# A change to a kernel

A Trainium2 kernel in raw Bass. Each change is traced through the code before it is run; then its result is given, and at the end why.

## The inputs

From the reference program:

~~~python
kernel_name = 'mk_macaron_d1_jaxref_r8_1ba0fc'
_drawn_inputs = setup_inputs
def setup_inputs(seed: int=0):
    np.random.seed(seed)
    _w = jnp.asarray
    def _L0_attn_setup():
        import jax, jax.numpy as jnp
        import numpy as np
        DIM = 128
        HEADS = 16
        DIM_HEAD = 64
        INNER = HEADS * DIM_HEAD
        EPS = 1e-10
        def safe_softmax(s):
            m = jnp.max(s, axis=-1, keepdims=True)
            e = jnp.exp(s - m)
            return e / (jnp.sum(e, axis=-1, keepdims=True) + EPS)
        key = jax.random.key(seed)
        ks = jax.random.split(key, 6)
        B, N = (4, 256)
        x = jax.random.normal(ks[0], (B, N, DIM), dtype=jnp.float32)
        s_in = 1.0 / np.sqrt(DIM)
        s_inner = 1.0 / np.sqrt(INNER)
        Wq = jax.random.uniform(ks[1], (INNER, DIM), jnp.float32, -s_in, s_in)
        Wk = jax.random.uniform(ks[2], (INNER, DIM), jnp.float32, -s_in, s_in)
        Wv = jax.random.uniform(ks[3], (INNER, DIM), jnp.float32, -s_in, s_in)
        Wo = jax.random.uniform(ks[4], (DIM, INNER), jnp.float32, -s_inner, s_inner)
        bo = jax.random.uniform(ks[5], (DIM,), jnp.float32, -s_inner, s_inner)
        return {'x': x, 'Wq': Wq, 'Wk': Wk, 'Wv': Wv, 'Wo': Wo, 'bo': bo}
    _L0_attn_in = _L0_attn_setup()
    def _L0_ffn_setup():
        import jax, jax.numpy as jnp
        import numpy as np
        TOP_K = 8
        key = jax.random.key(seed)
        k0, k1, k2, k3, k4 = jax.random.split(key, 5)
        B, S, D, E, F = (4, 256, 128, 64, 96)
        scale = 0.02
        return {'hidden_states': jax.random.normal(k0, (B, S, D), dtype=jnp.float32), 'gate_w': jax.random.normal(k1, (E, D), dtype=jnp.float32) * scale, 'gate_proj': jax.random.normal(k2, (E, D, F), dtype=jnp.float32) * scale, 'up_proj': jax.random.normal(k3, (E, D, F), dtype=jnp.float32) * scale, 'down_proj': jax.random.normal(k4, (E, F, D), dtype=jnp.float32) * scale}
    _L0_ffn_in = _L0_ffn_setup()
    _d = {'L0_attn_x': _L0_attn_in['x'], 'L0_attn_Wq': _L0_attn_in['Wq'], 'L0_attn_Wk': _L0_attn_in['Wk'], 'L0_attn_Wv': _L0_attn_in['Wv'], 'L0_attn_Wo': _L0_attn_in['Wo'], 'L0_attn_bo': _L0_attn_in['bo'], 'L0_ffn_gate_w': _L0_ffn_in['gate_w'], 'L0_ffn_gate_proj': _L0_ffn_in['gate_proj'], 'L0_ffn_up_proj': _L0_ffn_in['up_proj'], 'L0_ffn_down_proj': _L0_ffn_in['down_proj']}
    _x0 = _d['L0_attn_x']
    _d['L0_attn_x'] = jax.random.normal(jax.random.fold_in(jax.random.key(seed), 1), (16, 256, 128), dtype=_x0.dtype)
    del _x0
    return _d
def setup_inputs(seed=0):
    import zlib
    import numpy as np
    out = dict(_drawn_inputs(seed))
    spreads = {}
    factors = {'L0_attn_Wq': 4.633,
     'L0_attn_Wk': 4.598,
     'L0_attn_bo': 2.804,
     'L0_ffn_gate_w': 8.0,
     'L0_ffn_gate_proj': 8.0,
     'L0_ffn_up_proj': 8.0,
     'L0_ffn_down_proj': 8.0}
    for name, (base, spread) in spreads.items():
        noise = np.random.default_rng([zlib.crc32(name.encode()), seed]).standard_normal(out[name].shape)
        drawn = base * np.exp(spread * noise) if base else spread * noise
        out[name] = jnp.asarray(drawn.astype(out[name].dtype))
    for name, factor in factors.items():
        out[name] = (out[name] * factor).astype(out[name].dtype)
    return out
~~~

## The kernel

This version passes the check below.

~~~python
import concourse.bass as bass
from concourse import mybir
from contextlib import ExitStack
FP32 = mybir.dt.float32
FP32R = mybir.dt.float32r
ALU = mybir.AluOpType
ACT = mybir.ActivationFunctionType
AX = mybir.AxisListType
P = 128
D = 128
BATCH, SEQ = 16, 256
E, F, TOP_K = 64, 96, 8
HEADS, DH = 16, 64
INNER = HEADS * DH
LN_EPS, SOFTMAX_EPS = 1e-5, 1e-10
TILES = BATCH * SEQ // P
BT = 4
NB = BT * P
BLOCKS = TILES // BT
GE = 4
GROUPS = E // GE
FS = P // GE
CPG = F // FS
CHUNKS = GROUPS * CPG
GW = CPG * P
UNROLL = 2
LAG = 2
PAIR_CHUNKS = UNROLL * CHUNKS
STATS_AT, NORM_AT, TURN_AT, SPLIT_AT, LOGIT_AT, SHIFT_AT = 3, 6, 9, 11, 14, 17
EXP_AT, PROB_AT, TOP_AT, PICK_AT, WEIGHT_AT, WTURN_AT, WCOPY_AT = 19, 22, 25, 28, 31, 34, 36
PAIRS = HEADS // 2
def macaron_block(nc, x, wq, wk, wv, wo, bo, gate_w, gate_proj, up_proj, down_proj, out):
    x_v = x.rearrange("b (p s) d -> p b (s d)", s=2)
    out_v = out.rearrange("b (p s) d -> p b (s d)", s=2)
    ctx = ExitStack()
    with ctx:
        def sb(name, shape, dt=FP32, scope=ctx):
            return scope.enter_context(nc.sbuf_tensor(name, shape, dt))
        def sem(name):
            return ctx.enter_context(nc.semaphore(name))
        gate_hi = sb("gate_hi", [P, GROUPS, GW], FP32R)
        gate_lo = sb("gate_lo", [P, GROUPS, GW], FP32R)
        up_hi = sb("up_hi", [P, GROUPS, GW], FP32R)
        up_lo = sb("up_lo", [P, GROUPS, GW], FP32R)
        xs = sb("xs", [P, TILES + BT, D])
        spread = sb("spread", [P, GROUPS, P], FP32R)
        ident = sb("ident", [P, P])
        rw = sb("rw", [P, E])
        rw_hi = sb("rw_hi", [P, E], FP32R)
        rw_lo = sb("rw_lo", [P, E], FP32R)
        bias_row = sb("bias_row", [1, D])
        ones_row = sb("ones_row", [1, P])
        stats = sb("stats", [P, BT, 6])
        mean_var = sb("mean_var", [P, BT, 2])
        var_eps = sb("var_eps", [P, BT])
        rstd = sb("rstd", [P, BT])
        neg_half = sb("neg_half", [P, BT])
        spare = sb("spare", [P, 1])
        with ExitStack() as ffn_scope:
            def fb(name, shape, dt=FP32):
                return sb(name, shape, dt, ffn_scope)
            down_hi = fb("down_hi", [P, GROUPS, GW], FP32R)
            down_lo = fb("down_lo", [P, GROUPS, GW], FP32R)
            act_buf = fb("act_buf", [P, 3, NB])
            h_hi = fb("h_hi", [P, 2, NB], FP32R)
            h_lo = fb("h_lo", [P, 2, NB], FP32R)
            xnT_hi = fb("xnT_hi", [P, 2, NB], FP32R)
            xnT_lo = fb("xnT_lo", [P, 2, NB], FP32R)
            wT = fb("wT", [P, 2, NB], FP32R)
            rows = fb("rows", [P, BT, D])
            yT = fb("yT", [P, NB])
            probs = fb("probs", [P, BT, E])
            rest = fb("rest", [P, BT, E])
            best = fb("best", [P, BT, TOP_K])
            col = fb("col", [P, 6, BT])
        with ExitStack() as attn_scope:
            def ab(name, shape, dt=FP32):
                return sb(name, shape, dt, attn_scope)
            wq_s = ab("wq_s", [P, INNER])
            wk_s = ab("wk_s", [P, INNER])
            wv_s = ab("wv_s", [P, INNER])
            wo_s = ab("wo_s", [P, PAIRS, D])
            qkT = ab("qkT", [P, PAIRS, 2, SEQ])
            v_s = ab("v_s", [P, 2, INNER])
            prob = ab("prob", [P, 8, 2, SEQ])
            probT = ab("probT", [P, 4, 2, SEQ])
            ctxT = ab("ctxT", [P, PAIRS, SEQ])
            a_rows = ab("a_rows", [P, 2, D])
            a_xnT = ab("a_xnT", [P, SEQ])
            neg_max = ab("neg_max", [P, HEADS, 2])
            row_sum = ab("row_sum", [P, HEADS, 2])
            row_inv = ab("row_inv", [P, HEADS, 2])
        bank = [ctx.enter_context(nc.psum_tensor(f"bank{i}", [P, 512], FP32)) for i in range(8)]
        consts = sem("consts")
        x_in = sem("x_in")
        x_out = sem("x_out")
        small_in = sem("small_in")
        rw_split = sem("rw_split")
        def feed_forward(block, ph, loads):
            def s(name):
                return sem(f"{name}{ph}")
            stage_in = [s(f"stage_in{k}_") for k in range(3)]
            stage_hi, stage_lo = s("stage_hi"), s("stage_lo")
            chain = s("chain")
            var_ready, rstd_ready, xn_ready = s("var_ready"), s("rstd_ready"), s("xn_ready")
            xn_turned, xnT_ready = s("xn_turned"), s("xnT_ready")
            logits_done, shifted, exp_done = s("logits_done"), s("shifted"), s("exp_done")
            weights_ready, weights_turned, wT_ready = s("weights_ready"), s("weights_turned"), s("wT_ready")
            spread_done, gate_done, up_done = s("spread_done"), s("gate_done"), s("up_done")
            silu_done, scaled, h_done = s("silu_done"), s("scaled"), s("h_done")
            hi_done, lo_done, down_done = s("hi_done"), s("lo_done"), s("down_done")
            yT_done, y_turned, x_added = s("yT_done"), s("y_turned"), s("x_added")
            gate_ps, up_ps, w_ps = bank[0:2], bank[2:4], bank[4:6]
            y_ps, aux = bank[6], bank[7]
            LOADS = [(v[:, g, :], hi[:, g, :], lo[:, g, :]) for g in range(GROUPS) for v, hi, lo in loads]
            def positions():
                for c in range(PAIR_CHUNKS + LAG):
                    yield c, c // CHUNKS, c % CHUNKS
            @block.sync
            def _(sp):
                if ph == 0:
                    sp.dma_start(xs[:, 0:BT, :].rearrange("p (b s) d -> p b (s d)", s=2), x_v[:, 0:2, :]).then_inc(x_in, 16)
                for n, (view, _hi, _lo) in enumerate(LOADS):
                    if n >= 3:
                        sp.wait_ge(stage_lo, n - 2)
                    sp.dma_start(act_buf[:, n % 3, 0:GW], view).then_inc(stage_in[n % 3], 16)
                if ph == 1:
                    with sp.Fori(0, BLOCKS) as i:
                        sp.wait_ge(x_added, i + 1)
                        sp.dma_start(out_v[:, bass.ds(2 * i, 2), :],
                                     xs[:, bass.ds(BT * i, BT), :].rearrange("p (b s) d -> p b (s d)", s=2)).then_inc(x_out, 16)
                    sp.wait_ge(x_out, 16 * BLOCKS)
            @block.gpsimd
            def _(pool):
                if ph == 0:
                    nc.gpsimd.memset(ident[:, :], 0.0).then_inc(consts, 1)
                    nc.gpsimd.memset(spread[:, :, :].bitcast(FP32), 0.0).then_inc(consts, 1)
                    nc.gpsimd.memset(neg_half[:, :], -0.5).then_inc(consts, 1)
                    nc.gpsimd.memset(xs[:, TILES:TILES + BT, :], 0.0).then_inc(consts, 1)
                    pool.wait_ge(consts, 4)
                    nc.gpsimd.affine_select(out=ident[:, :], in_=ident[:, :], compare_op=ALU.not_equal, fill=1.0,
                                            base=0, pattern=[[-1, P]], channel_multiplier=1).then_inc(consts, 1)
                    wide = spread[:, :, :].rearrange("p g (i k) -> p (g i) k", k=FS)
                    nc.gpsimd.affine_select(out=wide, in_=wide.bitcast(FP32), compare_op=ALU.not_equal, fill=1.0,
                                            base=0, pattern=[[-1, E], [0, FS]], channel_multiplier=1).then_inc(consts, 1)
                    pool.wait_ge(consts, 6)
                    nc.gpsimd.affine_select(out=wide, in_=wide.bitcast(FP32), compare_op=ALU.not_equal, fill=1.0,
                                            base=-E, pattern=[[-1, E], [0, FS]], channel_multiplier=1).then_inc(consts, 1)
                def rstd_of(count):
                    pool.wait_ge(var_ready, count)
                    nc.gpsimd.tensor_tensor(rstd[:, :], var_eps[:, :], neg_half[:, :], ALU.pow).then_inc(rstd_ready, 1)
                rstd_of(1)
                with pool.Fori(0, BLOCKS // UNROLL) as i:
                    for c, blk, k in positions():
                        if c < PAIR_CHUNKS and k == STATS_AT:
                            rstd_of(i * UNROLL + blk + 2)
                        if c < PAIR_CHUNKS:
                            pool.wait_ge(hi_done, i * PAIR_CHUNKS + c + 1)
                            if c >= 2:
                                pool.wait_ge(down_done, i * PAIR_CHUNKS + c - 1)
                            nc.gpsimd.tensor_tensor(h_lo[:, c % 2, :], act_buf[:, c % 3, :], h_hi[:, c % 2, :].bitcast(FP32),
                                                    ALU.subtract).then_inc(lo_done, 1)
            @block.scalar
            def _(act):
                if ph == 0:
                    act.dma_start(rw[:, :], gate_w).then_inc(small_in, 16)
                    act.dma_start(xs[:, BT:TILES, :].rearrange("p (b s) d -> p b (s d)", s=2), x_v[:, 2:BATCH, :]).then_inc(x_in, 16)
                for n, (_view, hi, _lo) in enumerate(LOADS):
                    act.wait_ge(stage_in[n % 3], 16 * (n // 3 + 1))
                    nc.scalar.activation(hi, act_buf[:, n % 3, 0:GW], ACT.Copy).then_inc(stage_hi, 1)
                def exp_of(count):
                    act.wait_ge(shifted, count)
                    nc.scalar.activation(probs[:, :, :], rest[:, :, :], ACT.Exp).then_inc(exp_done, 1)
                def take_yT(down):
                    act.wait_ge(down_done, down)
                    nc.scalar.activation(yT[:, :], y_ps[:, :], ACT.Copy).then_inc(yT_done, 1)
                exp_of(1)
                with act.Fori(0, BLOCKS // UNROLL) as i:
                    for c, blk, k in positions():
                        if c < PAIR_CHUNKS:
                            act.wait_ge(gate_done, i * PAIR_CHUNKS + c + 1)
                            if c >= 3:
                                act.wait_ge(lo_done, i * PAIR_CHUNKS + c - 2)
                            nc.scalar.activation(act_buf[:, c % 3, :], gate_ps[c % 2][:, :], ACT.Silu).then_inc(silu_done, 1)
                        if 1 <= c <= PAIR_CHUNKS:
                            act.wait_ge(h_done, i * PAIR_CHUNKS + c)
                            if c >= 3:
                                act.wait_ge(down_done, i * PAIR_CHUNKS + c - 2)
                            nc.scalar.activation(h_hi[:, (c - 1) % 2, :], act_buf[:, (c - 1) % 3, :], ACT.Copy).then_inc(hi_done, 1)
                        if c == CHUNKS + LAG:
                            take_yT(i * PAIR_CHUNKS + CHUNKS)
                        if c < PAIR_CHUNKS and k == EXP_AT:
                            exp_of(i * UNROLL + blk + 2)
                    take_yT(i * PAIR_CHUNKS + PAIR_CHUNKS)
            @block.tensor
            def _(pe):
                def split_product(ps, hi, lo, m_hi, m_lo, start, stop):
                    nc.tensor.matmul(ps, hi, m_hi, start=start, stop=False)
                    nc.tensor.matmul(ps, hi, m_lo, start=False, stop=False)
                    return nc.tensor.matmul(ps, lo, m_hi, start=False, stop=stop)
                def turn_rows(ready, count, done):
                    pe.wait_ge(ready, count)
                    for t in range(BT):
                        last = nc.tensor.transpose(aux[:, t * P:(t + 1) * P], rows[:, t, :], ident[:, :])
                    last.then_inc(done, 1)
                def logits(count, slot):
                    pe.wait_ge(xnT_ready, count)
                    for t in range(BT):
                        a, b = t * P, (t + 1) * P
                        last = split_product(aux[:, t * E:(t + 1) * E], xnT_hi[:, slot, a:b], xnT_lo[:, slot, a:b],
                                             rw_hi[:, :], rw_lo[:, :], True, True)
                    last.then_inc(logits_done, 1)
                def turn_y(count, routings):
                    pe.wait_ge(yT_done, count)
                    pe.wait_ge(wT_ready, routings)
                    for t in range(BT):
                        last = nc.tensor.transpose(aux[:, t * P:(t + 1) * P], yT[:, t * P:(t + 1) * P], ident[:, :])
                    last.then_inc(y_turned, 1)
                pe.wait_ge(consts, 7)
                pe.wait_ge(rw_split, 2)
                turn_rows(xn_ready, 1, xn_turned)
                logits(1, 0)
                turn_rows(weights_ready, 2, weights_turned)
                pe.wait_ge(stage_lo, len(LOADS))
                with pe.Fori(0, BLOCKS // UNROLL) as i:
                    for c, blk, k in positions():
                        if c < PAIR_CHUNKS:
                            G, j = k // CPG, k % CPG
                            n = c // CPG
                            if j == 0:
                                if k == 0:
                                    pe.wait_ge(wT_ready, i * UNROLL + blk + 1)
                                if n >= 2:
                                    pe.wait_ge(scaled, i * PAIR_CHUNKS + CPG * (n - 1))
                                nc.tensor.matmul(w_ps[n % 2][:, :], spread[:, G, :], wT[:, blk, :],
                                                 start=True, stop=True).then_inc(spread_done, 1)
                            a, b = j * P, (j + 1) * P
                            if c >= 2:
                                pe.wait_ge(silu_done, i * PAIR_CHUNKS + c - 1)
                            split_product(gate_ps[c % 2][:, :], gate_hi[:, G, a:b], gate_lo[:, G, a:b],
                                          xnT_hi[:, blk, :], xnT_lo[:, blk, :], True, True).then_inc(gate_done, 1)
                            if c >= 2:
                                pe.wait_ge(h_done, i * PAIR_CHUNKS + c - 1)
                            split_product(up_ps[c % 2][:, :], up_hi[:, G, a:b], up_lo[:, G, a:b],
                                          xnT_hi[:, blk, :], xnT_lo[:, blk, :], True, True).then_inc(up_done, 1)
                        if c >= LAG:
                            d = c - LAG
                            kd = d % CHUNKS
                            G, a, b = kd // CPG, (kd % CPG) * P, (kd % CPG + 1) * P
                            pe.wait_ge(lo_done, i * PAIR_CHUNKS + d + 1)
                            if kd == 0 and d > 0:
                                pe.wait_ge(yT_done, i * UNROLL + 1)
                            split_product(y_ps[:, :], down_hi[:, G, a:b], down_lo[:, G, a:b],
                                          h_hi[:, d % 2, :], h_lo[:, d % 2, :], kd == 0, kd == CHUNKS - 1).then_inc(down_done, 1)
                        if c == CHUNKS + LAG:
                            turn_y(i * UNROLL + 1, i * UNROLL + 2)
                        if c < PAIR_CHUNKS:
                            nxt = i * UNROLL + blk + 2
                            if k == TURN_AT:
                                turn_rows(xn_ready, nxt, xn_turned)
                            if k == LOGIT_AT:
                                logits(nxt, 1 - blk)
                            if k == WTURN_AT:
                                turn_rows(weights_ready, 2 * nxt, weights_turned)
                    turn_y(i * UNROLL + 2, i * UNROLL + 3)
            @block.vector
            def _(dve):
                if ph == 0:
                    dve.wait_ge(small_in, 16)
                    nc.vector.tensor_copy(rw_hi[:, :], rw[:, :]).then_inc(rw_split, 1)
                    dve.wait_ge(rw_split, 1)
                    nc.vector.tensor_tensor(rw_lo[:, :], rw[:, :], rw_hi[:, :].bitcast(FP32), ALU.subtract).then_inc(rw_split, 1)
                    dve.wait_ge(x_in, 32)
                    dve.wait_ge(consts, 7)
                CHAIN = 2 + 5 + 7
                def over_experts(a):
                    return a.unsqueeze(2).broadcast_to([P, BT, E])
                def stage(k, tile0, done, nth, slot):
                    def step(ins, n):
                        ins.then_inc(chain, 1)
                        dve.wait_ge(chain, done + n)
                    if k == STATS_AT:
                        for t in range(BT):
                            last = nc.vector.bn_stats(stats[:, t, :], xs[:, bass.ds(tile0 + t, 1), :].rearrange("p a d -> p (a d)"))
                        step(last, 1)
                        nc.vector.memset(spare[:, :], 0.0)
                        for t in range(BT):
                            last = nc.vector.bn_aggr(mean_var[:, t, :], stats[:, t, :])
                        step(last, 2)
                        nc.vector.tensor_scalar(var_eps[:, :], mean_var[:, :, 1], LN_EPS, None, ALU.add).then_inc(var_ready, 1)
                    if k == NORM_AT:
                        dve.wait_ge(rstd_ready, nth)
                        for t in range(BT):
                            last = nc.vector.tensor_scalar(rows[:, t, :], xs[:, bass.ds(tile0 + t, 1), :].rearrange("p a d -> p (a d)"),
                                                           mean_var[:, t, 0:1], rstd[:, t:t + 1], ALU.subtract, ALU.mult)
                        last.then_inc(xn_ready, 1)
                    if k == SPLIT_AT:
                        dve.wait_ge(xn_turned, nth)
                        step(nc.vector.tensor_copy(xnT_hi[:, slot, :], aux[:, :]), 3)
                        nc.vector.tensor_tensor(xnT_lo[:, slot, :], aux[:, :], xnT_hi[:, slot, :].bitcast(FP32),
                                                ALU.subtract).then_inc(xnT_ready, 1)
                    lg = aux[:, 0:BT * E].rearrange("p (t e) -> p t e", e=E)
                    if k == SHIFT_AT:
                        dve.wait_ge(logits_done, nth)
                        step(nc.vector.tensor_reduce(col[:, 0, :], lg, AX.X, ALU.max), 4)
                        nc.vector.tensor_tensor(rest[:, :, :], lg, over_experts(col[:, 0, :]), ALU.subtract).then_inc(shifted, 1)
                    if k == PROB_AT:
                        dve.wait_ge(exp_done, nth)
                        step(nc.vector.tensor_reduce(col[:, 1, :], probs[:, :, :], AX.X, ALU.add), 5)
                        step(nc.vector.reciprocal(col[:, 2, :], col[:, 1, :]), 6)
                        nc.vector.tensor_tensor(probs[:, :, :], probs[:, :, :], over_experts(col[:, 2, :]), ALU.mult).then_inc(chain, 1)
                    if k == TOP_AT:
                        dve.wait_ge(chain, done + 7)
                        nc.vector.memset(spare[:, :], 0.0)
                        for t in range(BT):
                            last = nc.vector.max(best[:, t, :], probs[:, t, :])
                        last.then_inc(chain, 1)
                    if k == PICK_AT:
                        dve.wait_ge(chain, done + 8)
                        nc.vector.memset(spare[:, :], 0.0)
                        for t in range(BT):
                            last = nc.vector.match_replace(rest[:, t, :], best[:, t, :], probs[:, t, :], -1.0)
                        step(last, 9)
                        step(nc.vector.tensor_reduce(col[:, 3, :], best[:, :, :], AX.X, ALU.add), 10)
                        step(nc.vector.reciprocal(col[:, 4, :], col[:, 3, :]), 11)
                    if k == WEIGHT_AT:
                        step(nc.vector.tensor_scalar(col[:, 5, :], col[:, 4, :], -0.5, None, ALU.mult), 12)
                        step(nc.vector.scalar_tensor_tensor(out=rest[:, :, :], in0=rest[:, :, :], scalar=0.0, in1=probs[:, :, :],
                                                            op0=ALU.max, op1=ALU.subtract), 13)
                        nc.vector.tensor_tensor(probs[:, :, :], rest[:, :, :], over_experts(col[:, 5, :]), ALU.mult).then_inc(chain, 1)
                        dve.wait_ge(chain, done + CHAIN)
                        hi = rows[:, :, 0:E].bitcast(FP32R)
                        nc.vector.tensor_copy(hi, probs[:, :, :]).then_inc(weights_ready, 1)
                        dve.wait_ge(weights_ready, 2 * nth - 1)
                        nc.vector.tensor_tensor(rows[:, :, E:2 * E].bitcast(FP32R), probs[:, :, :], rows[:, :, 0:E],
                                                ALU.subtract).then_inc(weights_ready, 1)
                    if k == WCOPY_AT:
                        dve.wait_ge(weights_turned, nth)
                        nc.vector.tensor_copy(wT[:, slot, :], aux[:, :]).then_inc(wT_ready, 1)
                STAGES = (STATS_AT, NORM_AT, SPLIT_AT, SHIFT_AT, PROB_AT, TOP_AT, PICK_AT, WEIGHT_AT, WCOPY_AT)
                def add_y(count, tile0):
                    dve.wait_ge(y_turned, count)
                    here = xs[:, bass.ds(tile0, BT), :]
                    nc.vector.tensor_tensor(here, here, aux[:, :].rearrange("p (t d) -> p t d", d=D), ALU.add).then_inc(x_added, 1)
                def low_part(n):
                    _view, hi, lo = LOADS[n]
                    dve.wait_ge(stage_hi, n + 1)
                    nc.vector.tensor_tensor(lo, act_buf[:, n % 3, 0:GW], hi.bitcast(FP32), ALU.subtract).then_inc(stage_lo, 1)
                for n in range(len(LOADS)):
                    low_part(n)
                for k in STAGES:
                    stage(k, 0, 0, 1, 0)
                with dve.Fori(0, BLOCKS // UNROLL) as i:
                    for c, blk, k in positions():
                        if c < PAIR_CHUNKS:
                            at = i * PAIR_CHUNKS + c + 1
                            G = c // CPG
                            buf = act_buf[:, c % 3, :]
                            dve.wait_ge(silu_done, at)
                            if c % CPG == 0:
                                dve.wait_ge(spread_done, i * (PAIR_CHUNKS // CPG) + G + 1)
                            nc.vector.tensor_tensor(buf, buf, w_ps[G % 2][:, :], ALU.mult).then_inc(scaled, 1)
                            dve.wait_ge(scaled, at)
                            dve.wait_ge(up_done, at)
                            nc.vector.tensor_tensor(buf, buf, up_ps[c % 2][:, :], ALU.mult).then_inc(h_done, 1)
                            if k in STAGES:
                                nth = i * UNROLL + blk + 2
                                stage(k, (i * UNROLL + blk + 1) * BT, (i * UNROLL + blk + 1) * CHAIN, nth, 1 - blk)
                        if c == CHUNKS + LAG:
                            add_y(i * UNROLL + 1, i * UNROLL * BT)
                    add_y(i * UNROLL + 2, (i * UNROLL + 1) * BT)
        def attention(block):
            weights_in, q_scaled = sem("attn_weights_in"), sem("q_scaled")
            chain, var_ready, rstd_ready, xn_ready = sem("a_chain"), sem("a_var_ready"), sem("a_rstd_ready"), sem("a_xn_ready")
            xn_turned, xnT_ready, unit_done = sem("a_xn_turned"), sem("a_xnT_ready"), sem("unit_done")
            unit_taken = sem("unit_taken")
            scores_done, max_done, exp_done, sum_ready, inv_ready, scaled = (
                sem("scores_done"), sem("max_done"), sem("a_exp_done"), sem("sum_ready"), sem("inv_ready"), sem("a_scaled"))
            prob_turned, probT_ready, context_done, ctxT_ready = (sem("prob_turned"), sem("probT_ready"),
                                                                  sem("context_done"), sem("ctxT_ready"))
            out_done, added = sem("out_done"), sem("a_added")
            turn_ps, unit_ps, ctx_ps, out_ps = bank[4:8]
            UNITS = ([("qk", p) for p in range(6)] + [("v", (0, 0)), ("qk", 6), ("v", (1, 0)), ("qk", 7),
                                                       ("v", (0, 1)), ("v", (1, 1))])
            NU = len(UNITS)
            AHEAD = 4
            EXP_AHEAD = 3
            SCALED_AHEAD = 2
            def score_ps(h):
                return bank[h % 4]
            def later(b, h):
                return (b, h) if h < HEADS else (b + 1, h - HEADS)
            @block.sync
            def _(sp):
                for a, b in ((wq_s[:, :], wq), (wk_s[:, :], wk), (wv_s[:, :], wv), (wo_s[:, :, :], wo)):
                    sp.dma_start(a, b).then_inc(weights_in, 16)
                sp.dma_start(bias_row[:, :], bo).then_inc(weights_in, 16)
            @block.gpsimd
            def _(pool):
                nc.gpsimd.memset(ones_row[:, :], 1.0).then_inc(q_scaled, 1)
                pool.wait_ge(weights_in, 16 * 5)
                nc.gpsimd.tensor_scalar(wq_s[:, :], wq_s[:, :], DH ** -0.5, None, ALU.mult).then_inc(q_scaled, 1)
                def rstd_of(n):
                    pool.wait_ge(var_ready, n + 1)
                    nc.gpsimd.tensor_tensor(rstd[:, 0:2], var_eps[:, 0:2], neg_half[:, 0:2], ALU.pow).then_inc(rstd_ready, 1)
                rstd_of(0)
                rstd_of(1)
                with pool.Fori(0, BATCH) as b:
                    rstd_of(b + 2)
            @block.tensor
            def _(pe):
                def turn_xn(n, first):
                    pe.wait_ge(xn_ready, n + 1)
                    if not first:
                        pe.wait_ge(unit_taken, n * NU)
                    for s in range(2):
                        last = nc.tensor.transpose(unit_ps[:, s * P:(s + 1) * P], a_rows[:, s, :], ident[:, :])
                    last.then_inc(xn_turned, 1)
                def unit(n, u):
                    what, w = UNITS[u]
                    if u == 0:
                        pe.wait_ge(xnT_ready, n + 1)
                    else:
                        pe.wait_ge(unit_taken, n * NU + u)
                    if what == "v":
                        s, half = w
                        last = nc.tensor.matmul(unit_ps[:, :], a_xnT[:, s * P:(s + 1) * P],
                                                wv_s[:, half * 512:(half + 1) * 512], start=True, stop=True)
                    else:
                        for m, weights in enumerate((wq_s, wk_s)):
                            last = nc.tensor.matmul(unit_ps[:, m * SEQ:(m + 1) * SEQ], weights[:, w * P:(w + 1) * P],
                                                    a_xnT[:, :], start=True, stop=True)
                    last.then_inc(unit_done, 1)
                def scores(n, p, first=False):
                    pe.wait_ge(unit_taken, n * NU + UNITS.index(("qk", p)) + 1)
                    if not first:
                        pe.wait_ge(exp_done, n * HEADS + 2 * p - 2)
                    for qt in range(2):
                        for hh in range(2):
                            r = DH * hh
                            last = nc.tensor.matmul(score_ps(2 * p + hh)[:, qt * SEQ:(qt + 1) * SEQ],
                                                    qkT[r:r + DH, p, 0, qt * P:(qt + 1) * P], qkT[r:r + DH, p, 1, :],
                                                    start=True, stop=True)
                    last.then_inc(scores_done, 1)
                def turn(b, h):
                    pe.wait_ge(scaled, b * HEADS + h + 1)
                    if h >= 1:
                        pe.wait_ge(probT_ready, b * HEADS + h)
                    for kt in range(2):
                        for qt in range(2):
                            last = nc.tensor.transpose(turn_ps[:, kt * SEQ + qt * P:kt * SEQ + (qt + 1) * P],
                                                       prob[:, h % 8, qt, kt * P:(kt + 1) * P], ident[:, :])
                    last.then_inc(prob_turned, 1)
                def context(b, p):
                    pe.wait_ge(probT_ready, b * HEADS + 2 * p + 2)
                    if p >= 1:
                        pe.wait_ge(ctxT_ready, b * PAIRS + p)
                    for kt in range(2):
                        for hh in range(2):
                            r, h = DH * hh, 2 * p + hh
                            last = nc.tensor.matmul(ctx_ps[r:r + DH, 0:SEQ], v_s[:, kt, h * DH:(h + 1) * DH],
                                                    probT[:, h % 4, kt, :], start=(kt == 0), stop=(kt == 1))
                    last.then_inc(context_done, 1)
                def project(b, s):
                    here = out_ps[:, s * D:(s + 1) * D]
                    for p in range(PAIRS):
                        nc.tensor.matmul(here, ctxT[:, p, s * P:(s + 1) * P], wo_s[:, p, :], start=(p == 0), stop=False)
                    nc.tensor.matmul(here, ones_row[:, :], bias_row[:, :], start=False, stop=True).then_inc(out_done, 1)
                pe.wait_ge(weights_in, 16 * 5)
                pe.wait_ge(q_scaled, 2)
                turn_xn(0, True)
                for u in range(NU):
                    unit(0, u)
                turn_xn(1, False)
                scores(0, 0, True)
                scores(0, 1, True)
                with pe.Fori(0, BATCH) as b:
                    for t in range(PAIRS):
                        turn(b, 2 * t)
                        n, h = later(b, 2 * t + AHEAD)
                        scores(n, h // 2)
                        turn(b, 2 * t + 1)
                        unit(b + 1, UNITS.index(("qk", t)))
                        if t >= 1:
                            context(b, t - 1)
                        if t in (5, 6):
                            unit(b + 1, UNITS.index(("v", (t - 5, 0))))
                    unit(b + 1, NU - 2)
                    context(b, PAIRS - 1)
                    pe.wait_ge(ctxT_ready, b * PAIRS + PAIRS)
                    project(b, 0)
                    unit(b + 1, NU - 1)
                    project(b, 1)
                    turn_xn(b + 2, False)
            @block.scalar
            def _(act):
                def take_qk(n, p, first):
                    act.wait_ge(unit_done, n * NU + UNITS.index(("qk", p)) + 1)
                    if not first:
                        act.wait_ge(scores_done, n * PAIRS + p + 1 - PAIRS)
                    nc.scalar.activation(qkT[:, p, :, :].rearrange("p a q -> p (a q)"), unit_ps[:, :], ACT.Copy).then_inc(unit_taken, 1)
                def take_v(n, u, first):
                    s, half = UNITS[u][1]
                    act.wait_ge(unit_done, n * NU + u + 1)
                    if not first:
                        act.wait_ge(context_done, n * PAIRS - PAIRS + 4 * (half + 1))
                    nc.scalar.activation(v_s[:, s, half * 512:(half + 1) * 512], unit_ps[:, :], ACT.Copy).then_inc(unit_taken, 1)
                def exps(n, h, first=False):
                    act.wait_ge(max_done, n * HEADS + h + 1)
                    if not first:
                        act.wait_ge(prob_turned, n * HEADS + h - 7)
                    for qt in range(2):
                        last = nc.scalar.activation(prob[:, h % 8, qt, :], score_ps(h)[:, qt * SEQ:(qt + 1) * SEQ], ACT.Exp,
                                                    bias=neg_max[:, h, qt:qt + 1], accum_out=row_sum[:, h, qt:qt + 1])
                    last.then_inc(exp_done, 1)
                def take_turned(b, h):
                    act.wait_ge(prob_turned, b * HEADS + h + 1)
                    if h >= 4:
                        act.wait_ge(context_done, b * PAIRS + (h - 4) // 2 + 1)
                    nc.scalar.activation(probT[:, h % 4, :, :].rearrange("p k q -> p (k q)"), turn_ps[:, :],
                                         ACT.Copy).then_inc(probT_ready, 1)
                for u, (what, w) in enumerate(UNITS):
                    if what == "v":
                        take_v(0, u, True)
                    else:
                        take_qk(0, w, True)
                for h in range(EXP_AHEAD):
                    exps(0, h, True)
                def body(b, first):
                    for h in range(HEADS):
                        t = h // 2
                        take_turned(b, h)
                        if h % 2:
                            take_qk(b + 1, t, False)
                        exps(*later(b, h + EXP_AHEAD), first=first and h + EXP_AHEAD < 8)
                        if h % 2:
                            if t in (5, 6):
                                take_v(b + 1, UNITS.index(("v", (t - 5, 0))), False)
                    take_v(b + 1, NU - 2, False)
                    take_v(b + 1, NU - 1, False)
                body(0, True)
                with act.Fori(1, BATCH) as b:
                    body(b, False)
            @block.vector
            def _(dve):
                CHAIN = 2
                def row(n, s):
                    return xs[:, bass.ds(2 * n + s, 1), :].rearrange("p a d -> p (a d)")
                def normalise(n, part):
                    if part == 0:
                        for s in range(2):
                            last = nc.vector.bn_stats(stats[:, s, :], row(n, s))
                        last.then_inc(chain, 1)
                        dve.wait_ge(chain, n * CHAIN + 1)
                        nc.vector.memset(spare[:, :], 0.0)
                        for s in range(2):
                            last = nc.vector.bn_aggr(mean_var[:, s, :], stats[:, s, :])
                        last.then_inc(chain, 1)
                        dve.wait_ge(chain, n * CHAIN + 2)
                        nc.vector.tensor_scalar(var_eps[:, 0:2], mean_var[:, 0:2, 1], LN_EPS, None, ALU.add).then_inc(var_ready, 1)
                    else:
                        dve.wait_ge(rstd_ready, n + 1)
                        for s in range(2):
                            last = nc.vector.tensor_scalar(a_rows[:, s, :], row(n, s), mean_var[:, s, 0:1], rstd[:, s:s + 1],
                                                           ALU.subtract, ALU.mult)
                        last.then_inc(xn_ready, 1)
                def take_xn(n):
                    dve.wait_ge(xn_turned, n + 1)
                    nc.vector.tensor_copy(a_xnT[:, :], unit_ps[:, 0:SEQ]).then_inc(xnT_ready, 1)
                def maxes(n, h):
                    dve.wait_ge(scores_done, n * PAIRS + h // 2 + 1)
                    nc.vector.tensor_reduce(neg_max[:, h, :], score_ps(h)[:, :].rearrange("p (t k) -> p t k", k=SEQ),
                                            AX.X, ALU.max, negate=True).then_inc(max_done, 1)
                def scale(n, h):
                    dve.wait_ge(exp_done, n * HEADS + h + 1)
                    nc.vector.tensor_scalar(row_inv[:, h, :], row_sum[:, h, :], SOFTMAX_EPS, None, ALU.add).then_inc(sum_ready, 1)
                    dve.wait_ge(sum_ready, n * HEADS + h + 1)
                    nc.vector.reciprocal(row_inv[:, h, :], row_inv[:, h, :]).then_inc(inv_ready, 1)
                    dve.wait_ge(inv_ready, n * HEADS + h + 1)
                    for qt in range(2):
                        last = nc.vector.tensor_scalar(prob[:, h % 8, qt, :], prob[:, h % 8, qt, :], row_inv[:, h, qt:qt + 1],
                                                       None, ALU.mult)
                    last.then_inc(scaled, 1)
                def take_context(b, p):
                    dve.wait_ge(context_done, b * PAIRS + p + 1)
                    nc.vector.tensor_copy(ctxT[:, p, :], ctx_ps[:, 0:SEQ]).then_inc(ctxT_ready, 1)
                normalise(0, 0)
                normalise(0, 1)
                take_xn(0)
                normalise(1, 0)
                normalise(1, 1)
                take_xn(1)
                for h in range(AHEAD):
                    maxes(0, h)
                for h in range(SCALED_AHEAD):
                    scale(0, h)
                with dve.Fori(0, BATCH) as b:
                    for h in range(HEADS):
                        t = h // 2
                        if h % 2 == 0 and t >= 2:
                            take_context(b, t - 2)
                        maxes(*later(b, h + AHEAD))
                        scale(*later(b, h + SCALED_AHEAD))
                        if h == 3:
                            normalise(b + 2, 0)
                        if h == 7:
                            normalise(b + 2, 1)
                    take_context(b, PAIRS - 2)
                    take_context(b, PAIRS - 1)
                    dve.wait_ge(out_done, 2 * b + 2)
                    here = xs[:, bass.ds(2 * b, 2), :]
                    nc.vector.tensor_tensor(here, here, out_ps[:, 0:2 * D].rearrange("p (s d) -> p s d", d=D),
                                            ALU.add).then_inc(added, 1)
                    take_xn(b + 2)
        with nc.Block() as block:
            feed_forward(block, 0, [(gate_proj, gate_hi, gate_lo), (up_proj, up_hi, up_lo), (down_proj, down_hi, down_lo)])
        with nc.Block() as block:
            attention(block)
        with nc.Block() as block:
            feed_forward(block, 1, [(down_proj, down_hi, down_lo)])
_SHAPE = (16, 256, 128)
def kernel(**inputs):
    import numpy as _np
    import concourse.bacc as _bacc
    from concourse import mybir as _mybir
    from concourse.bass_utils import run_bass_kernel_spmd as _run
    a = {k[3:]: _np.asarray(v) for k, v in inputs.items()}
    def columns(w):
        w = w.reshape(GROUPS, GE, D, CPG, FS).transpose(2, 0, 3, 1, 4)
        return w.reshape(D, GROUPS, GW)
    down = a["ffn_down_proj"].reshape(GROUPS, GE, CPG, FS, D).transpose(1, 3, 0, 2, 4).reshape(P, GROUPS, GW)
    laid = {
        "x": a["attn_x"],
        "wq": a["attn_Wq"].T, "wk": a["attn_Wk"].T, "wv": a["attn_Wv"].T,
        "wo": a["attn_Wo"].T.reshape(PAIRS, P, D).transpose(1, 0, 2),
        "bo": a["attn_bo"].reshape(1, D),
        "gate_w": a["ffn_gate_w"].T,
        "gate_proj": columns(a["ffn_gate_proj"]), "up_proj": columns(a["ffn_up_proj"]), "down_proj": down,
    }
    nc = _bacc.Bacc("TRN2", target_bir_lowering=False, num_devices=1)
    arrays, args = {}, {}
    for name, v in laid.items():
        arrays[f"in_{name}"] = v = _np.ascontiguousarray(v)
        args[name] = nc.dram_tensor(f"in_{name}", v.shape, _mybir.dt.from_np(v.dtype), kind="ExternalInput").ap()
    args["out"] = nc.dram_tensor("out_x", _SHAPE, _mybir.dt.float32, kind="ExternalOutput").ap()
    macaron_block(nc, **args)
    r = _run(nc, [arrays], core_ids=[0])
    return r.results[0]["out_x"]
~~~

## The check

Each version is built for the chip and then run in the instruction-level simulator with its race detector on. The run must end, and the outputs must be finite and agree with the reference within bounds. A version can fail by a data race, a semaphore race, a deadlock, NaN or inf, wrong values, a read of memory that it has not written, or a refusal by the build. The simulator fills memory that was never written with NaN and refuses most reads of bytes that still belong to an earlier tile.

## Change 1, to the kernel above

~~~diff
--- before.py
+++ after.py
@@ -24,7 +24,7 @@
 CHUNKS = GROUPS * CPG
 GW = CPG * P
 UNROLL = 2
-LAG = 2
+LAG = 3
 PAIR_CHUNKS = UNROLL * CHUNKS
 STATS_AT, NORM_AT, TURN_AT, SPLIT_AT, LOGIT_AT, SHIFT_AT = 3, 6, 9, 11, 14, 17
 EXP_AT, PROB_AT, TOP_AT, PICK_AT, WEIGHT_AT, WTURN_AT, WCOPY_AT = 19, 22, 25, 28, 31, 34, 36
@@ -62,8 +62,8 @@
             down_hi = fb("down_hi", [P, GROUPS, GW], FP32R)
             down_lo = fb("down_lo", [P, GROUPS, GW], FP32R)
             act_buf = fb("act_buf", [P, 3, NB])
-            h_hi = fb("h_hi", [P, 2, NB], FP32R)
-            h_lo = fb("h_lo", [P, 2, NB], FP32R)
+            h_hi = fb("h_hi", [P, LAG, NB], FP32R)
+            h_lo = fb("h_lo", [P, LAG, NB], FP32R)
             xnT_hi = fb("xnT_hi", [P, 2, NB], FP32R)
             xnT_lo = fb("xnT_lo", [P, 2, NB], FP32R)
             wT = fb("wT", [P, 2, NB], FP32R)
@@ -110,7 +110,7 @@
             silu_done, scaled, h_done = s("silu_done"), s("scaled"), s("h_done")
             hi_done, lo_done, down_done = s("hi_done"), s("lo_done"), s("down_done")
             yT_done, y_turned, x_added = s("yT_done"), s("y_turned"), s("x_added")
-            gate_ps, up_ps, w_ps = bank[0:2], bank[2:4], bank[4:6]
+            gate_ps, up_ps, w_ps = bank[0:2], bank[2:5], bank[5]
             y_ps, aux = bank[6], bank[7]
             LOADS = [(v[:, g, :], hi[:, g, :], lo[:, g, :]) for g in range(GROUPS) for v, hi, lo in loads]
             def positions():
@@ -156,9 +156,9 @@
                             rstd_of(i * UNROLL + blk + 2)
                         if c < PAIR_CHUNKS:
                             pool.wait_ge(hi_done, i * PAIR_CHUNKS + c + 1)
-                            if c >= 2:
-                                pool.wait_ge(down_done, i * PAIR_CHUNKS + c - 1)
-                            nc.gpsimd.tensor_tensor(h_lo[:, c % 2, :], act_buf[:, c % 3, :], h_hi[:, c % 2, :].bitcast(FP32),
+                            if c >= LAG:
+                                pool.wait_ge(down_done, i * PAIR_CHUNKS + c - LAG + 1)
+                            nc.gpsimd.tensor_tensor(h_lo[:, c % LAG, :], act_buf[:, c % 3, :], h_hi[:, c % LAG, :].bitcast(FP32),
                                                     ALU.subtract).then_inc(lo_done, 1)
             @block.scalar
             def _(act):
@@ -184,9 +184,9 @@
                             nc.scalar.activation(act_buf[:, c % 3, :], gate_ps[c % 2][:, :], ACT.Silu).then_inc(silu_done, 1)
                         if 1 <= c <= PAIR_CHUNKS:
                             act.wait_ge(h_done, i * PAIR_CHUNKS + c)
-                            if c >= 3:
-                                act.wait_ge(down_done, i * PAIR_CHUNKS + c - 2)
-                            nc.scalar.activation(h_hi[:, (c - 1) % 2, :], act_buf[:, (c - 1) % 3, :], ACT.Copy).then_inc(hi_done, 1)
+                            if c - 1 >= LAG:
+                                act.wait_ge(down_done, i * PAIR_CHUNKS + c - LAG)
+                            nc.scalar.activation(h_hi[:, (c - 1) % LAG, :], act_buf[:, (c - 1) % 3, :], ACT.Copy).then_inc(hi_done, 1)
                         if c == CHUNKS + LAG:
                             take_yT(i * PAIR_CHUNKS + CHUNKS)
                         if c < PAIR_CHUNKS and k == EXP_AT:
@@ -226,23 +226,24 @@
                     for c, blk, k in positions():
                         if c < PAIR_CHUNKS:
                             G, j = k // CPG, k % CPG
-                            n = c // CPG
-                            if j == 0:
-                                if k == 0:
-                                    pe.wait_ge(wT_ready, i * UNROLL + blk + 1)
-                                if n >= 2:
-                                    pe.wait_ge(scaled, i * PAIR_CHUNKS + CPG * (n - 1))
-                                nc.tensor.matmul(w_ps[n % 2][:, :], spread[:, G, :], wT[:, blk, :],
-                                                 start=True, stop=True).then_inc(spread_done, 1)
                             a, b = j * P, (j + 1) * P
+                            if k == 0:
+                                pe.wait_ge(xnT_ready, i * UNROLL + blk + 1)
                             if c >= 2:
                                 pe.wait_ge(silu_done, i * PAIR_CHUNKS + c - 1)
                             split_product(gate_ps[c % 2][:, :], gate_hi[:, G, a:b], gate_lo[:, G, a:b],
                                           xnT_hi[:, blk, :], xnT_lo[:, blk, :], True, True).then_inc(gate_done, 1)
-                            if c >= 2:
-                                pe.wait_ge(h_done, i * PAIR_CHUNKS + c - 1)
-                            split_product(up_ps[c % 2][:, :], up_hi[:, G, a:b], up_lo[:, G, a:b],
+                            if c >= 3:
+                                pe.wait_ge(h_done, i * PAIR_CHUNKS + c - 2)
+                            split_product(up_ps[c % 3][:, :], up_hi[:, G, a:b], up_lo[:, G, a:b],
                                           xnT_hi[:, blk, :], xnT_lo[:, blk, :], True, True).then_inc(up_done, 1)
+                            if j == 0:
+                                if k == 0:
+                                    pe.wait_ge(wT_ready, i * UNROLL + blk + 1)
+                                if c >= 1:
+                                    pe.wait_ge(scaled, i * PAIR_CHUNKS + c)
+                                nc.tensor.matmul(w_ps[:, :], spread[:, G, :], wT[:, blk, :],
+                                                 start=True, stop=True).then_inc(spread_done, 1)
                         if c >= LAG:
                             d = c - LAG
                             kd = d % CHUNKS
@@ -251,7 +252,7 @@
                             if kd == 0 and d > 0:
                                 pe.wait_ge(yT_done, i * UNROLL + 1)
                             split_product(y_ps[:, :], down_hi[:, G, a:b], down_lo[:, G, a:b],
-                                          h_hi[:, d % 2, :], h_lo[:, d % 2, :], kd == 0, kd == CHUNKS - 1).then_inc(down_done, 1)
+                                          h_hi[:, d % LAG, :], h_lo[:, d % LAG, :], kd == 0, kd == CHUNKS - 1).then_inc(down_done, 1)
                         if c == CHUNKS + LAG:
                             turn_y(i * UNROLL + 1, i * UNROLL + 2)
                         if c < PAIR_CHUNKS:
@@ -359,10 +360,10 @@
                             dve.wait_ge(silu_done, at)
                             if c % CPG == 0:
                                 dve.wait_ge(spread_done, i * (PAIR_CHUNKS // CPG) + G + 1)
-                            nc.vector.tensor_tensor(buf, buf, w_ps[G % 2][:, :], ALU.mult).then_inc(scaled, 1)
+                            nc.vector.tensor_tensor(buf, buf, w_ps[:, :], ALU.mult).then_inc(scaled, 1)
                             dve.wait_ge(scaled, at)
                             dve.wait_ge(up_done, at)
-                            nc.vector.tensor_tensor(buf, buf, up_ps[c % 2][:, :], ALU.mult).then_inc(h_done, 1)
+                            nc.vector.tensor_tensor(buf, buf, up_ps[c % 3][:, :], ALU.mult).then_inc(h_done, 1)
                             if k in STAGES:
                                 nth = i * UNROLL + blk + 2
                                 stage(k, (i * UNROLL + blk + 1) * BT, (i * UNROLL + blk + 1) * CHAIN, nth, 1 - blk)
~~~

### Trace

1. The hunks in order.
   - `LAG` goes from 2 to 3. This moves the down product, `positions()` and the `c == CHUNKS + LAG` point.
   - `h_hi` and `h_lo` go from `[P, 2, NB]` to `[P, LAG, NB]`.
   - PSUM: `up_ps` becomes `bank[2:5]` and `w_ps` becomes the single `bank[5]`.
   - Pool: `h_lo` slot `c % LAG`, with the `down_done` wait from c = 3.
   - Scalar: `h_hi` slot `(c - 1) % LAG`, with the `down_done` wait from c = 4.
   - Tensor: the spread matmul moves behind gate and up and waits on `scaled`. A `xnT_ready` wait is added, and `up_ps[c % 3]` is guarded by `h_done`.
   - Tensor: the down product reads slot `d % LAG`.
   - Vector: reads `w_ps[:, :]` and `up_ps[c % 3]`.

2. Sizes. `E, F = 64, 96`, GE = 4, so GROUPS = 16, FS = 32, CPG = 3, CHUNKS = 48, GW = 384 and PAIR_CHUNKS = 96. TILES = 32, BT = 4 and NB = 512. A slot of `h_hi` is 512 × 4 = 2048 bytes per partition. The two new slots add 4096 bytes. Does that fit? The weights alone are large, so the sum is formed in bytes.

3. Buffers in the outer scope, bytes per partition.
   - `gate_hi`, `gate_lo`, `up_hi`, `up_lo`: 4 × 16 × 384 × 4 = 98304.
   - `xs`: 36 × 128 × 4 = 18432, giving 116736.
   - `spread`: 16 × 128 × 4 = 8192, giving 124928.
   - `ident` 512 gives 125440. The three `rw` tensors, 3 × 256 = 768, give 126208.
   - `bias_row` and `ones_row`, 512 each, give 127232. They have one partition, but their bytes are reserved on all.
   - `stats` 96, `mean_var` 32, `var_eps`, `rstd` and `neg_half` 16 each, `spare` 4: 180, giving 127412.

4. Buffers of `ffn_scope` after the change.
   - `down_hi`, `down_lo`: 49152.
   - `act_buf`: 3 × 2048 = 6144, giving 55296.
   - `h_hi`, `h_lo`: 2 × 6144 = 12288, giving 67584.
   - `xnT_hi`, `xnT_lo`: 8192, giving 75776. `wT` 4096 gives 79872.
   - `rows` 2048 and `yT` 2048 give 83968.
   - `probs` and `rest`, 1024 each, give 86016. `best` 128 and `col` 96 give 86240.

   All of these are live together, because the scope closes only after `col`. The peak is 127412 + 86240 = 213652 bytes.

5. The attention scope is opened after `ffn_scope` has closed, so it reuses the same bytes. It holds 12288 + 4096 + 16384 + 8192 + 16384 + 8192 + 8192 + 1024 + 1024 + 384 = 76160, which is below 86240. The FFN scope therefore sets the peak.

6. The limit. The Trainium skill's SBUF page gives 224 KiB active per partition on trn2, less 16 KiB of DMA-descriptor scratch, about 208 KiB usable: 212992 bytes. Before the change the peak was 213652 − 4096 = 209556, which left 3436 bytes. After it the peak is 660 bytes above the limit. Padding could only raise the sum. The page writes "≈208", so a small margin of doubt stays, but nothing printed releases any of these bytes earlier. The allocation near the end of the scope would find no room.

7. Would the schedule hold if the space were there? PSUM first: `gate_ps` banks 0-1, `up_ps` 2-4, `w_ps` 5, `y_ps` 6, `aux` 7. That is eight disjoint banks of 2 KiB each, and no engine gains an illegal operand.

8. `w_ps`: can the spread matmul overwrite bank 5 while Vector reads it? At c = 3 PE waits `scaled >= i*96 + 3`, which is chunk 2's multiply, the last reader of group 0. At c = 93 it waits for 93. At c = 0 of the next trip PE has passed down d = 95, which needed `lo_done` 96, hence `hi_done`, `h_done` and `scaled` 96. Vector reads group 1 only after `spread_done` 2. Bank 5 is ordered.

9. `up_ps[c % 3]`: at c = 3 PE waits `h_done >= 1`, chunk 0's reader of bank 2. At c = 50 (slot 2) it waits 48, which is chunk 47, also slot 2. Since 96 % 3 = 0, the next trip restarts at slot 0 with all 96 `h_done` already implied by the final down products.

10. `h_hi` and `h_lo`: Scalar at c = 4 writes slot 0 for chunk 3 after `down_done >= 1`. Pool at c = 3 waits the same value. In a middle trip, chunk 50 (slot 2) waits 48, the completion of chunk 47. `act_buf` keeps three slots, and Silu for c waits `lo_done` c − 2, which is chunk c − 3. No reader is overtaken.

11. Could it hang? At c = 3 PE needs `scaled` 3, which needs silu 3, `spread_done` 1 and the earlier `h_done` 2. All of those come from PE work issued at c ≤ 2. At c = 51 PE takes d = 48 and waits `yT_done` 1. Scalar supplies it at its c = 51 after `gate_done` 52 (already issued by PE), `h_done` 51, `down_done` 48 and `down_done` 48 again for `take_yT`; d = 47 ran at PE c = 50. `turn_y` then writes `aux` with k = 3, before `TURN_AT` 9. Vector's `add_y` at c = 51 reads it before the NORM stage, whose `xn_ready` gates the next turn. The cycle is open.

12. The added `xnT_ready` wait for blk = 1 asks i*2 + 2, issued in the Vector stage at k = 11 of blk 0. The gate and up products need only the split rows, while `wT_ready` still precedes the spread product. Both close.

13. Forecast. The riskiest new access at run time, the single `w_ps` bank, is closed by the `scaled` wait. The byte total is met before any instruction runs and does not depend on schedule: 213652 against 212992. A refusal for lack of SBUF space is expected when the kernel is built, with `yT`, `probs` or a later small tensor as the first not to fit.

Verdict before the run: the build refuses it (chance of passing: 10 in 100).

### Result

The version was refused by the build.

~~~text
AssertionError: ran out of SBUF while allocating tensor rest (dt.float32[128, 4, 64]); need 1024B, have 352B (base=228992, top=229344)
  line 647, in kernel: macaron_block(nc, **args)
  line 73, in macaron_block: rest = fb("rest", [P, BT, E])
  line 61, in fb: return sb(name, shape, dt, ffn_scope)
  line 38, in sb: return scope.enter_context(nc.sbuf_tensor(name, shape, dt))
~~~

## Trying a fix

Step 6 found this overflow. The message stops at `rest`, which needs 1024 bytes with 352 left; `best` and `col` follow, leaving 896 missing. `rows` lies idle from `SPLIT_AT` until `WEIGHT_AT`, so its first half can hold `rest`, and all three `h_hi`/`h_lo` slots stay.

~~~diff
--- before.py
+++ after.py
@@ -71,5 +71,5 @@
             yT = fb("yT", [P, NB])
             probs = fb("probs", [P, BT, E])
-            rest = fb("rest", [P, BT, E])
+            rest = rows[:, :, 0:E]
             best = fb("best", [P, BT, TOP_K])
             col = fb("col", [P, 6, BT])
~~~

With `rest` a view, `best` and `col` take 224 of the 352 bytes. `SHIFT_AT` writes after the `xn_turned` wait; `WEIGHT_AT` overwrites after the last read of `rest`, behind `done + CHAIN`; `weights_turned` precedes the next `NORM_AT`. The new risks are the strided operand, above all in `scalar_tensor_tensor`, and a schedule fault hidden by the refusal. Steps 8 to 12 hold, so passing is likely. Chance of passing: 86 in 100.

The patched version passed the check.

The run confirms that `rest` as a view of `rows` makes the version fit, by the tries' figures with 128 bytes to spare. It passed the check and was not run on a chip. The patch cures the fault and keeps every part of the change; it gives up only separate storage for `rest`. Taking `h_lo` back to two slots would free 2048 bytes, but would undo part of the change.

## Why change 1 failed

The rule is capacity: every `fb` tensor is allocated before `ffn_scope` closes, so their sizes add to those of the outer scope. The limit comes from the message and the sizes from the code. Before the change the scope ended at 226144, 3200 bytes below top, and that slack protected these lines. Two more slots of 2048 bytes exceed it.

On a chip. The build refuses this version, so no program exists and nothing reaches a chip.

The trace in hindsight. Steps 2 to 6 decided it: the byte total exceeds the limit.

Step 6, "which left 3436 bytes" and "660 bytes above the limit": by the message's figures the scope had 3200 left before and is 896 over after. The 236-byte difference is likely padding and a small reserve that the trace's sum left out.

Step 13, "with `yT`, `probs` or a later small tensor as the first not to fit": the forecast covers `rest`, but the tensor could have been named. By the trace's own sums `yT` ends at 211380 and `probs` at 212404, both under 212992. `rest` would end at 213428 and is the first to fail, as the message says.

The refusal settles the doubt about "≈208": the limit does bind. The ordering arguments of steps 8 to 12 were not run on the failing version. The patched version keeps the same schedule and passed, which agrees with them.

To carry over. When a change adds slots to a tensor in a nearly full SBUF scope, total every tensor live in that scope in bytes, with the reserved scratch and padding, and find the first allocation that crosses the limit.
